# A change to a kernel

A Trainium2 kernel in raw Bass. Each change is traced through the code before it is run; then its result is given, and at the end why.

## The inputs

The reference program's inputs, by name, type and shape:

~~~text
L0_attn_a_x: float32 [4, 1024, 128]
L0_attn_a_Wqkv: float32 [128, 384]
L0_attn_a_bqkv: float32 [384]
L0_attn_a_Wout: float32 [128, 128]
L0_attn_a_bout: float32 [128]
L0_attn_b_Wqkv_w: float32 [384, 128]
L0_attn_b_Wqkv_b: float32 [384]
L0_attn_b_out_w: float32 [128, 128]
L0_attn_b_out_b: float32 [128]
L0_attn_b_distance_decay: float32 [1]
L0_ffn_norm_w: float32 [128]
L0_ffn_w_macro: float32 [4, 128]
L0_ffn_w_micro: float32 [4, 2, 128]
L0_ffn_w1: float32 [8, 256, 128]
L0_ffn_w2: float32 [8, 128, 256]
L1_attn_a_W_qkvb: float32 [3088, 128]
L1_attn_a_W_o: float32 [128, 1024]
L1_attn_a_ln_g: float32 [128]
L1_attn_a_ln_b: float32 [128]
L1_ffn_base_w: float32 [128, 128]
L1_ffn_base_b: float32 [128]
L1_ffn_lora_A: float32 [128, 8]
L1_ffn_lora_B: float32 [8, 8, 128]
L1_ffn_router_w: float32 [8, 128]
L1_ffn_router_b: float32 [8]
~~~

## The kernel

This version passes the check below. Parts that the changes do not touch are left out, as marked.

~~~python
import math
from contextlib import ExitStack
import concourse.bass as bass
from concourse import mybir
ALU = mybir.AluOpType
ACT = mybir.ActivationFunctionType
F32 = mybir.dt.float32
BF16 = mybir.dt.bfloat16
I32 = mybir.dt.int32
AX = mybir.AxisListType.X
P = 128
D = 128
BATCH, SEQ = 4, 1024
TOK = BATCH * SEQ
TILES = TOK // P
TPB = SEQ // P
HEADS, HD = 16, 8
# ... lines 18 to 24 left out
    def sb(self, name, shape, dt=F32):
# ... lines 26 to 30 left out
def counter(engine, sem, base=0):
# ... lines 32 to 40 left out
def over_mid(ap, n):
    return ap.unsqueeze(1).to_broadcast([ap.shape[0], n, ap.shape[1]])
def layer_norm(nc, tag, X, XN, XT, ident, gain=None, shift=None, residual=None,
               beside=None):
    beside = beside or {}
    GROUP = 8
    STEPS = TILES // GROUP
    with ExitStack() as stack:
# ... lines 49 to 66 left out
        def _(dve):
            link = counter(dve, step_done)
            link(dve.memset(eps[:], LN_EPS))
            def normalise_step(s):
                dve.wait_ge(std_ready, s + 1)
                link(dve.reciprocal(rstd[:, cut[s]], std[:, cut[s]]))
                for t in range(GROUP * s, GROUP * (s + 1)):
                    scaled = dve.tensor_scalar(XN[:, t, :], X[:, t, :], neg_mean[:, t:t + 1], rstd[:, t:t + 1],
                                               ALU.add, ALU.mult)
                if gain is not None:
# ... lines 77 to 79 left out
                    scaled = dve.tensor_tensor(XN[:, c, :], XN[:, c, :], over_mid(shift, GROUP), ALU.add)
                scaled.then_inc(normed, 1)
# ... lines 82 to 89 left out
        def _(act):
            for s, c in enumerate(cut):
# ... lines 92 to 98 left out
                act.activation(std[:, c], var[:, c], ACT.Sqrt, bias=eps[:, 0:1],
                               scale=1.0 / D).then_inc(std_ready, 1)
# ... lines 101 to 136 left out
GH = 4
VW = 32
WIN = 2 * SEQ - P
def norm_and_project(nc, tag, X, w, V, parts_dram, scale, head_of, ident, safe, wide, operands, fetch,
                     damp=None, prepare=None):
    VERS = 1 if damp is None else 2
    UNITS = 2 * VERS
    RING = 2 * UNITS
    HALF_TILES = TPB // 2
    with ExitStack() as stack:
        kk = Kit(nc, stack)
        XN = kk.sb(f"{tag}_XN", [P, 2, TPB, D])
# ... lines 149 to 174 left out
        weights_in = kk.sem(f"{tag}_weights_in")
# ... lines 176 to 193 left out
        def _(pe):
# ... lines 195 to 201 left out
            def project(s, which):
                pe.wait_ge(xt_out, s + 1)
                if s >= 1:
                    pe.wait_ge(biased, (s - 1) * UNITS + which + 1)
# ... lines 206 to 226 left out
            pe.wait_ge(weights_in, 1)
            project(0, 0)
            project(0, 1)
            for s in range(BATCH):
                more = s + 1 < BATCH
# ... lines 232 to 243 left out
        def _(dve):
# ... lines 245 to 260 left out
            def take(s, which):
# ... lines 262 to 264 left out
                dve.wait_ge(projected, 2 * s + which + 1)
                dve.tensor_scalar(full[:, x % RING, :], qk_ps[:, which, :], w["b_qk"][:, which:which + 1],
                                  scale if which == 0 else 1.0, ALU.add, ALU.mult).then_inc(biased, 1)
# ... lines 268 to 292 left out
            dve.wait_ge(weights_in, 1)
# ... lines 294 to 322 left out
        def _(act):
            def spread(s):
# ... lines 325 to 331 left out
                act.activation(std[:, cut[s]], var[:, cut[s]], ACT.Sqrt, bias=eps[:, 0:1],
                               scale=1.0 / D).then_inc(std_ready, 1)
            def keep_turned(s):
                act.wait_ge(turned, s + 1)
                if s >= 2:
                    act.wait_ge(v_done, 2 * (s - 1))
                act.copy(XT[:, s % 2, :], turned_ps[:, :, :].rearrange("p t q -> p (t q)")).then_inc(xt_out, 1)
# ... lines 339 to 344 left out
            def square_of(s, which):
# ... lines 346 to 348 left out
                act.activation(squares[:, which, :], full[:, x % RING, :], ACT.Square).then_inc(squared, 1)
# ... lines 350 to 356 left out
            if prepare:
                act.wait_ge(weights_in, 1)
                prepare(act).then_inc(prepared, 1)
# ... lines 360 to 380 left out
        def _(sp):
            fetch(sp)
            sp.sem_inc(weights_in, 1)
            for s in range(BATCH):
                for part, done in enumerate((part1, part2, part3)):
                    for i in range(UNITS):
                        x = s * UNITS + i
                        v, which = divmod(i, 2)
                        slot = 2 - part if which else part
                        sp.wait_ge(done, x + 1)
                        sp.dma_start(parts_dram[v, which, :, slot * HD:(slot + 1) * HD, s * SEQ:(s + 1) * SEQ],
                                     parts[:, x % RING, part, :]).then_inc(stored[x % RING], 16)
# ... lines 393 to 414 left out
        half, hs, at = hg % 2, slice(hg * GH, (hg + 1) * GH), bass.ds(b * SEQ, SEQ)
# ... lines 416 to 441 left out
def attend(nc, tag, V, operands, parts_dram, tables, op, out_all, ident):
    QT = TPB
    UNITS = QT * GH
# ... lines 445 to 447 left out
    with ExitStack() as stack:
# ... lines 449 to 471 left out
        exped = k.sem(f"{tag}_exped")
# ... lines 473 to 478 left out
        inverted = k.sem(f"{tag}_inverted")
# ... lines 480 to 483 left out
        def _(sp):
            sp.wait_ge(operands.loaded[0], operands.all_in)
            with sp.Fori(0, HEADS // GH) as hg:
                with sp.Fori(0, BATCH // 2) as bp:
                    for half in range(2):
                        sp.wait_ge(group_done, hg * 4 + bp * 2 + (half + 1))
                        for rows, which, order in ((q_rows, 0, Q_SLOTS), (k_rows, 1, K_SLOTS)):
                            for n, slot in enumerate(order):
                                src = parts_dram[0, which, :, slot * HD:(slot + 1) * HD].rearrange("h e t -> e h t")
                                sp.dma_start(
                                    rows[n * HD:(n + 1) * HD, half, :, :],
                                    src[:, bass.ds(hg * GH, GH), bass.ds(bp * (2 * SEQ) + half * SEQ, SEQ)],
                                ).then_inc(loaded[half], 16)
        @block.gpsimd
        def _(pool):
            pool.memset(zero[:, :], 0.0).then_inc(zero_set, 1)
            pool.wait_ge(zero_set, 1)
            with pool.Fori(0, HEADS // GH) as hg:
                if tables.get("per_group"):
                    for j in range(GH):
# ... lines 504 to 506 left out
                        pool.tensor_tensor(table[:, j, :], tables["distance"][:, :],
                                           tables["slopes"][:, bass.ds(hg * GH + j, 1)].to_broadcast([P, WIN]),
                                           ALU.mult).then_inc(table_set, 1)
                with pool.Fori(0, BATCH // 2) as bp:
                    for half in range(2):
                        g = hg * 4 + bp * 2
                        pool.wait_ge(group_done, g + (half + 1))
                        src = V[:, bass.ds(bp * (2 * TPB) + half * TPB, TPB), bass.ds(hg * (GH * HD), GH * HD)]
                        pool.tensor_copy(v_cols[:, half, :, :, 0:HD],
                                         src.rearrange("p t (h e) -> p t h e", e=HD)).then_inc(v_set, 1)
# ... lines 517 to 521 left out
        def _(pe):
            pe.sem_inc(group_done, 2)
            with pe.Fori(0, HEADS // GH) as hg:
                with pe.Fori(0, BATCH // 2) as bp:
                    for half in range(2):
# ... lines 527 to 537 left out
                        def turn(n):
                            pe.wait_ge(exped, g * UNITS + (n + 1))
# ... lines 540 to 580 left out
                        pe.sem_inc(group_done, 1)
        @block.vector
        def _(dve):
            if tables.get("per_group"):
                dve.sem_inc(tables["free"], 1)
            with dve.Fori(0, HEADS // GH) as hg:
# ... lines 587 to 589 left out
                with dve.Fori(0, BATCH // 2) as bp:
                    for half in range(2):
# ... lines 592 to 598 left out
                        def norm(qt):
                            dve.wait_ge(o_turned, g * QT + (qt + 1))
                            heads = ot_ps[:, 0:P].rearrange("p (h e) -> p h e", e=VW)
                            dve.reciprocal(inv_sum[:, qt, :], heads[:, :, HD]).then_inc(inverted, 1)
                            dve.wait_ge(inverted, g * QT + (qt + 1))
                            dst = out_all[:, bass.ds(bp * (2 * TPB) + (half * TPB + qt), 1),
                                          bass.ds(hg * (GH * HD), GH * HD)]
                            dve.tensor_tensor(dst.rearrange("p o (h e) -> p (o h) e", e=HD),
                                              heads[:, :, 0:HD], over(inv_sum[:, qt, :], HD),
                                              ALU.mult).then_inc(normed, 1)
                        for n in range(UNITS):
# ... lines 610 to 616 left out
                            dve.tensor_tensor_reduce(out=probs[:, n % RING, :], in0=s_ps[:, n % 2, :], in1=t,
                                                     scale=1.0, scalar=-3e38, op0=op, op1=ALU.max,
# ... lines 619 to 627 left out
                if tables.get("per_group"):
                    dve.wait_ge(maxed, (hg + 1) * (BATCH * UNITS))
                    dve.sem_inc(tables["free"], 1)
        @block.scalar
        def _(act):
            with act.Fori(0, HEADS // GH) as hg:
                with act.Fori(0, BATCH // 2) as bp:
                    for half in range(2):
# ... lines 636 to 647 left out
                        for n in range(UNITS):
                            act.wait_ge(negated, g * UNITS + (n + 1))
                            act.activation(probs[:, n % RING, :], probs[:, n % RING, :], ACT.Exp,
                                           bias=neg_max[:, n:n + 1]).then_inc(exped, 1)
                            if n >= 1:
                                right(n - 1)
                            if n % GH == 2 and n > GH:
                                take_sum(n // GH - 1)
                        right(UNITS - 1)
                        take_sum(QT - 1)
def attend_transposed(nc, tag, V, operands, joined, ident, table=None, slopes=None, span=None, X=None, w_out=None,
                      b_out=None, kept=None):
    by_dve = table is not None
    HG = HEADS // GH
    JT = TPB
    UNITS = JT * GH
# ... lines 664 to 670 stand in the diff
        return (hg * UNITS + n) % SLOTS
    def part(h, J, c):
        lo, hi = span(h, J)
        lo, hi = max(lo, c * BANK), min(hi, (c + 1) * BANK)
        return (lo, hi) if lo < hi else None
    EARLY = 2 * (BATCH - 1)
    KNOWN = (HG - 1) * GH * HD
    FINISHED = (0, 1, 2, 3, EARLY, 4, 5, EARLY + 1)
    def result(n):
        b, half = divmod(n % EARLY, 2)
        return s_ps[:, b, half * BANK:(half + 1) * BANK]
    with ExitStack() as stack:
# ... lines 683 to 685 left out
        warm = k.sb(f"{tag}_warm", [P, 1])
        taken = k.sb(f"{tag}_taken", [P, 2, SEQ])
        dense = k.sb(f"{tag}_dense", [P, SEQ * HEADS // P])
        inverse = k.sb(f"{tag}_inverse", [P, SEQ])
        w_last = k.sb(f"{tag}_w_last", [P, D])
        spreader = k.sb(f"{tag}_spreader", [P, P])
        update = k.sb(f"{tag}_update", [P, 2, 4, D])
        s_ps = k.ps(f"{tag}_s_ps", [P, SLOTS, SEQ])
# ... lines 694 to 696 left out
        exped = k.sem(f"{tag}_exped")
# ... lines 698 to 701 left out
        moved = [k.sem(f"{tag}_moved{half}") for half in range(2)]
        sums_kept = [k.sem(f"{tag}_sums_kept{half}") for half in range(2)]
        gathered = k.sem(f"{tag}_gathered")
        inverted = k.sem(f"{tag}_inverted")
        inverse_kept = k.sem(f"{tag}_inverse_kept")
        spread = k.sem(f"{tag}_spread")
        biased_x = k.sem(f"{tag}_biased_x")
        scaled = k.sem(f"{tag}_scaled")
# ... lines 710 to 720 left out
        MOVES = 16 * GH
        sums_dram, inverse_dram = kept
        @block.sync
        def _(sp):
            def move(b, hg, past=0):
                sp.wait_ge(o_out, b * (2 * HG) + (2 * hg + 6 - past * 2 * HG))
                at = bass.ds(b * SEQ - past * SEQ, SEQ)
                for j in range(GH):
                    to = slice((hg * GH + j) * HD, (hg * GH + j + 1) * HD)
                    sp.dma_start(joined[to, at], taken[VW * j:VW * j + HD, hg % 2, :]).then_inc(moved[hg % 2], 16)
                sp.dma_start(sums_dram[bass.ds(b * HEADS + (hg * GH - past * HEADS), GH), :],
                             taken[HD:P:VW, hg % 2, :]).then_inc(sums_kept[hg % 2], 16)
            def of_batch(kept, b, n=HEADS):
                return kept[bass.ds(b * HEADS - HEADS, n), :]
            def gather(b, last=0):
                sp.wait_ge(sums_kept[0], b * 32)
                sp.wait_ge(sums_kept[1], b * 32 - last * 16)
                n = HEADS - last * GH
# ... lines 739 to 745 stand in the diff
            def spread_out(b, last=0):
                sp.wait_ge(inverse_kept, b * 16)
                n = HEADS - last * GH
# ... lines 749 to 755 stand in the diff
                    if not (final and hg == HG):
                        ahead(b, hg)
                    if hg >= 2:
                        move(b, hg - 2)
                    elif not first:
                        move(b, HG - 1, 1)
                    if not first and hg >= 2:
                        (gather, keep, spread_out)[hg - 2](b)
            batch(0, True, False)
            with sp.Fori(1, BATCH - 1) as b:
                batch(b, False, False)
            sp.wait_ge(w_cleared, 1)
            source = ident if w_out is None else w_out
            for j in range(GH):
                sp.dma_start(w_last[VW * j:VW * j + HD, :], source[KNOWN + HD * j:KNOWN + HD * (j + 1), :]).then_inc(w_in, 16)
            batch(BATCH - 1, False, True)
            gather(BATCH, 1)
            keep(BATCH, 1)
            spread_out(BATCH, 1)
        @block.gpsimd
        def _(pool):
# ... lines 777 to 791 stand in the diff
                pool.wait_ge(update_out, n + 1)
                x = X[:, 4 * n:4 * n + 4, :]
                pool.tensor_tensor(x, x, update[:, n % 2, :, :], ALU.add).then_inc(updated, 1)
        @block.tensor
        def _(pe):
            pe.sem_inc(summed, 2)
            def scores(hg, n, b):
                J, j = divmod(n, GH)
                half = hg % 2
                if n == 0:
                    pe.wait_ge(loaded[half], b * (HG // 2 * operands.all_in) + (hg // 2 + 1) * operands.all_in)
                at = hg * UNITS + n
                back = at - SLOTS if at >= SLOTS else max(m for m in range(-SLOTS, 0) if slot(0, m + NB) == slot(0, at))
                pe.wait_ge(exped, b * NB + (back + 1 + SLOTS))
                for c in range(2):
                    if not part(hg * GH + j, J, c):
                        continue
                    left, right = part(hg * GH + j, J, c)
# ... lines 810 to 814 left out
            def sum_up(hg, J, c, b):
                if J == 0:
                    pe.wait_ge(o_out, b * (2 * HG) + (2 * hg + 3 + c))
                if c == 0:
                    if J == 0:
                        pe.wait_ge(v_set, b * HG + (hg + 1))
                    pe.wait_ge(exped, b * NB + (hg * UNITS + GH * (J + 1) + SLOTS))
                for j in range(GH):
                    h = hg * GH + j
                    meets = [i for i in range(JT) if part(h, i, c)]
                    if J not in meets:
                        continue
                    left, right = part(h, J, c)
                    seen = part(h, J - 1, c)[1] if J > meets[0] else left
# ... lines 829 to 838 left out
            def batch(b, first, final):
                for hg in range(HG):
                    for n in range(UNITS):
                        m = n + SLOTS
                        if m < UNITS:
                            scores(hg, m, b)
                        elif hg + 1 < HG:
                            scores(hg + 1, m - UNITS, b)
                        elif not final:
                            scores(0, m - UNITS, b + 1)
                        if n % GH == GH - 1:
                            sum_up(hg, n // GH, 0, b)
                        if n % GH == 1:
                            if n > GH:
                                sum_up(hg, n // GH - 1, 1, b)
                            elif hg:
                                sum_up(hg - 1, JT - 1, 1, b)
                            elif not first:
                                sum_up(HG - 1, JT - 1, 1, b - 1)
                if final:
                    sum_up(HG - 1, JT - 1, 1, b)
            for n in range(SLOTS):
                scores(0, n, 0)
            batch(0, True, False)
            with pe.Fori(1, BATCH - 1) as b:
                batch(b, False, False)
            batch(BATCH - 1, False, True)
            def finish(n):
                if n < EARLY:
                    pe.wait_ge(scaled, n // 2 + 1)
                    pe.wait_ge(exped, BATCH * NB + SLOTS)
                else:
                    pe.wait_ge(scaled, BATCH)
                    pe.wait_ge(divided, n - EARLY + 1)
                    pe.wait_ge(update_out, n - EARLY + 1)
                for t in range(4):
                    at = (4 * n + t) * P
                    to = result(n)[:, t * P:(t + 1) * P]
                    if n >= EARLY:
                        pe.matmul(to, joined[0:KNOWN, at:at + P], (ident if w_out is None else w_out)[0:KNOWN, :],
                                  start=True, stop=False)
                        last = pe.matmul(to, taken[:, (HG - 1) % 2, at - (BATCH - 1) * SEQ:at - (BATCH - 1) * SEQ + P],
                                         w_last[:, :], start=False, stop=True)
                    elif w_out is None:
                        last = pe.transpose(to, joined[:, at:at + P], ident)
                    else:
                        last = pe.matmul(to, joined[:, at:at + P], w_out, start=True, stop=True)
                last.then_inc(projected, 1)
            def spread_sums(c):
                pe.wait_ge(o_out, BATCH * (2 * HG) + (3 + c))
                pe.matmul(o_ps[:, c, :], spreader[:, :],
                          taken[:, (HG - 1) % 2, c * BANK:(c + 1) * BANK], start=True, stop=True).then_inc(sums_spread, 1)
# ... lines 891 to 898 left out
        def _(act):
            act.sem_inc(exped, SLOTS)
            act.activation(warm[:, :], ident[:, 0:1], ACT.Exp)
            def batch(b):
                for hg in range(HG):
                    for n in range(UNITS):
                        J, j = divmod(n, GH)
                        lo, hi = span(hg * GH + j, J)
                        act.wait_ge(adjusted if by_dve else scored, b * NB + (hg * UNITS + n + 1))
                        if j == 0:
                            act.wait_ge(summed, b * (HG * JT) + (hg * JT + J + 1))
                        act.activation(probs[:, J % 2, j, lo:hi], s_ps[:, slot(hg, n), lo:hi], ACT.Exp).then_inc(exped, 1)
            with act.Fori(0, BATCH) as b:
                batch(b)
            for n in range(EARLY):
                act.wait_ge(projected, FINISHED.index(n) + 1)
# ... lines 915 to 918 left out
        def _(dve):
            dve.sem_inc(o_out, 4)
            def take_sums(b, hg, c):
                if c == 0:
                    dve.wait_ge(left_summed, b * HG + (hg + 1))
                    if hg >= 2 or not isinstance(b, int) or b:
                        dve.wait_ge(moved[hg % 2], b * (2 * MOVES) + hg // 2 * MOVES)
                        dve.wait_ge(sums_kept[hg % 2], b * 32 + hg // 2 * 16)
                else:
                    dve.wait_ge(summed, b * (HG * JT) + (hg * JT + JT + 2))
                dst = taken[:, hg % 2, c * BANK:(c + 1) * BANK]
                dve.tensor_copy(dst, o_ps[:, c, :]).then_inc(o_out, 1)
            def adjust(b, hg, n):
                J, j = divmod(n, GH)
                lo, hi = span(hg * GH + j, J)
                side = J // (JT // 2)
                left, right = max(lo, side * SIDE), min(hi, (side + 1) * SIDE)
                dve.wait_ge(scored, b * NB + (hg * UNITS + n + 1))
                at = SEQ - P - J * P
                near, held = table[:, at + left:at + right], s_ps[:, slot(hg, n), left:right]
                if slopes is None:
                    ins = dve.tensor_tensor(held, held, near, ALU.mult)
                else:
                    h = hg * GH + j
# ... lines 943 to 959 stand in the diff
                dve.tensor_tensor(x, x, result(n).rearrange("p (t d) -> p t d", d=D), ALU.add)
            def divide(c):
                dve.wait_ge(sums_spread, c + 1)
                held = taken[:, (HG - 1) % 2, c * BANK:(c + 1) * BANK]
                dve.reciprocal(o_ps[:, c, :], o_ps[:, c, :]).then_inc(spread_inverted, 1)
                dve.wait_ge(spread_inverted, c + 1)
                dve.tensor_tensor(held, held, o_ps[:, c, :], ALU.mult).then_inc(divided, 1)
            def batch(b, first, final):
# ... lines 968 to 982 stand in the diff
                        if n in TAKE_AT:
                            c = TAKE_AT.index(n)
                            if hg:
# ... lines 986 to 1003 stand in the diff
                dve.wait_ge(biased_x, BATCH)
            for c in range(2):
                divide(c)
            for n in range(EARLY, EARLY + 2):
                add(n)
def turn_heads(nc, tag, out, joined, ident, X, b_out):
    with ExitStack() as stack:
        k = Kit(nc, stack)
        t_ps = k.ps(f"{tag}_t_ps", [P, 2, 4, P])
# ... lines 1013 to 1025 left out
        def _(act):
            for s in range(STEPS):
                act.wait_ge(turned, s + 1)
                act.copy(joined[:, 4 * P * s:4 * P * (s + 1)],
                         t_ps[:, s % 2, :, :].rearrange("p t q -> p (t q)")).then_inc(copied, 1)
        @block.vector
        def _(dve):
            for s in range(STEPS):
                x = X[:, 4 * s:4 * s + 4, :]
                dve.tensor_tensor(x, x, over_mid(b_out, 4), ALU.add)
def project_out(nc, tag, joined, w_out, X):
    with ExitStack() as stack:
# ... lines 1038 to 1043 left out
        def _(pe):
            for s in range(STEPS):
                for t in range(4):
                    at = (4 * s + t) * P
                    last = pe.matmul(y_ps[:, s, t, :], joined[:, at:at + P], w_out, start=True, stop=True)
# ... lines 1049 to 1055 left out
def alibi_slopes():
    start = 2.0 ** (-2.0 ** (-(math.log2(HEADS) - 3)))
    return [start ** i for i in range(HEADS)]
class Constants:
    def __init__(self, k, upper, bias_dram, kept_sums):
        self.kept_sums = kept_sums
        self.v_cols = upper.sb("v_cols", [P, 2, TPB, GH, VW])
        self.slopes = upper.sb("slopes", [P, HEADS])
# ... lines 1064 to 1069 left out
    def scratch(self, k):
        self.slope_of = k.sb("slope_of", [HEADS, 1])
        self.diagonal = k.sb("slope_diagonal", [HEADS, HEADS])
        self.size = k.sb("bias_size", [HEADS, SEQ])
        self.rest = k.sb("bias_rest", [HEADS, SEQ])
        self.rows = k.sb("bias_rows_sb", [HEADS, 4, SEQ], BF16)
    def count(self, pool):
        half = SEQ // 2
# ... lines 1078 to 1085 left out
    def make(self, dve, ident, ident_ready):
# ... lines 1087 to 1092 left out
        link(dve.memset(self.v_cols[:, :, :, :, HD:HD + 1], 1.0))
        dve.wait_ge(ident_ready, 2)
        link(dve.tensor_tensor(self.diagonal[:, :], self.slopes[0:HEADS, :], ident[0:HEADS, 0:HEADS], ALU.mult))
# ... lines 1096 to 1098 left out
        link(dve.tensor_scalar(self.size[:, :], self.away[0:HEADS, :], self.slope_of[:, 0:1], None, ALU.mult))
# ... lines 1100 to 1110 left out
def attention_layer(nc, tag, X, w, ident, operands, head_of, fetch, attend_all, safe, damp=None, prepare=None):
    with ExitStack() as stack:
# ... lines 1113 to 1115 left out
        norm_and_project(nc, f"{tag}_qkv", X, w, V, operands.parts_dram, 1.0 / math.sqrt(HD), head_of, ident, safe,
                         wide, operands, fetch, damp, prepare)
        joined = k.sb(f"{tag}_joined", [P, TOK])
        attend_all(wide, V, joined)
# ... lines 1120 to 1128 left out
def alibi_attention(nc, tag, X, w, ident, parts_dram, const, head_of, fetch):
    with ExitStack() as stack:
# ... lines 1131 to 1133 left out
        def attend_all(wide, V, joined):
            def direct():
                attend_transposed(nc, f"{tag}_direct", V, operands, joined, ident, table=const.distance,
                                  slopes=const.slopes, span=alibi_span, X=X, w_out=w["out"], b_out=w["b_out"], kept=const.kept_sums)
            def general():
                with ExitStack() as inner:
# ... lines 1140 to 1143 left out
                    turn_heads(nc, f"{tag}_turn", out, joined, ident, X, w["b_out"])
                    project_out(nc, f"{tag}_out", joined, w["out"], X)
            choose(nc, wide, direct, general)
        attention_layer(nc, tag, X, w, ident, operands, head_of, fetch, attend_all, SAFE_BAND_SCORE)
def decay_attention(nc, tag, X, w, ident, parts_dram, const, head_of, fetch):
    with ExitStack() as stack:
# ... lines 1150 to 1155 left out
        def make_tables(act):
# ... lines 1157 to 1160 left out
            act.activation(table[:, 0, :], table[:, 0, :], ACT.Exp, scale=rate[:, 0:1])
            return act.activation(damp[:, :], damp[:, :], ACT.Exp, scale=rate[:, 0:1])
        def attend_all(wide, V, joined):
            def direct():
                attend_transposed(nc, f"{tag}_direct", V, operands, joined, ident, table=table[:, 0, :],
                                  X=X, w_out=w["out"], b_out=w["b_out"], kept=const.kept_sums)
            def general():
                with ExitStack() as inner:
                    out = Kit(nc, inner).sb(f"{tag}_heads", [P, TILES, D])
                    attend(nc, f"{tag}_att", V, operands, parts_dram, {"buffer": table}, ALU.mult, out, ident)
                    turn_heads(nc, f"{tag}_turn", out, joined, ident, X, w["b_out"])
                    project_out(nc, f"{tag}_out", joined, w["out"], X)
# ... lines 1173 to 1175 left out
def centred_attention(nc, tag, X, ident, parts_dram, shift_dram, const, head_of):
    with ExitStack() as stack:
        k = Kit(nc, stack)
        XN = k.sb(f"{tag}_XN", [P, TILES, D])
# ... lines 1180 to 1182 left out
        joined = k.sb(f"{tag}_joined", [P, TOK])
        attend_transposed(nc, f"{tag}_att", XN, operands, joined, ident, X=X, kept=const.kept_sums)
def norm_and_centre(nc, tag, X, XN, parts_dram, shift_dram, head_of, operands, ident):
    with ExitStack() as stack:
# ... lines 1187 to 1217 left out
        joined = k.sem(f"{tag}_joined")
# ... lines 1219 to 1227 left out
        def _(pe):
# ... lines 1229 to 1236 left out
            for s in range(BATCH):
# ... lines 1238 to 1240 left out
                if s >= 2:
                    pe.wait_ge(joined, s - 1)
# ... lines 1243 to 1247 left out
        def _(dve):
# ... lines 1249 to 1270 left out
            def join(s):
                dve.wait_ge(norm_done, s + 1)
                link(dve.tensor_reduce(longest[:, s:s + 1], norm[:, s % 2, :], AX, ALU.max))
                dve.scalar_tensor_tensor(out=norm[:, s % 2, :], in0=norm[:, s % 2, :], scalar=longest[:, s:s + 1],
                                         in1=norm_ps[:, s % 2, :], op0=ALU.mult, op1=ALU.add).then_inc(joined, 1)
# ... lines 1276 to 1289 left out
        def _(act):
            def spread(s):
# ... lines 1292 to 1298 left out
                act.activation(std[:, cut[s]], var[:, cut[s]], ACT.Sqrt, bias=eps[:, 0:1],
                               scale=1.0 / D).then_inc(std_ready, 1)
# ... lines 1301 to 1317 left out
            def norms(s):
# ... lines 1319 to 1321 left out
                act.activation(norm[:, s % 2, :], norm_ps[:, s % 2, :], ACT.Sqrt).then_inc(norm_done, 1)
            def shifts(s):
                act.wait_ge(joined, s + 1)
# ... lines 1325 to 1329 left out
            for s in range(BATCH):
# ... lines 1331 to 1337 left out
                if s + 2 < BATCH:
                    spread(s + 2)
            shifts(BATCH - 1)
        @block.gpsimd
        def _(pool):
            pool.memset(operands.v_cols[:], 0.0).then_inc(v_cleared, 1)
            pool.wait_ge(v_cleared, 1)
            pool.memset(operands.v_cols[:, :, :, :, HD:HD + 1], 1.0)
# ... lines 1346 to 1350 left out
        def _(sp):
# ... lines 1352 to 1354 left out
            for s in range(BATCH):
                for part, done in enumerate((part1, part2, part3)):
                    sp.wait_ge(done, s + 1)
                    for which in range(2):
                        slot = 2 - part if which else part
                        sp.dma_start(parts_dram[0, which, :, slot * HD:(slot + 1) * HD, s * SEQ:(s + 1) * SEQ],
                                     parts[:, s % 2, part, :]).then_inc(parts_stored[s % 2], 16)
# ... lines 1362 to 1381 left out
def mixture(nc, tag, X, Z, w, ident, fetch):
    UP_BANKS = 2
    NC = LOOPS * CHUNKS
    with ExitStack() as stack:
# ... lines 1386 to 1394 left out
        warm = k.sb(f"{tag}_warm", [P, 1])
# ... lines 1396 to 1424 left out
        exped = k.sem(f"{tag}_exped")
# ... lines 1426 to 1436 left out
        inverted = k.sem(f"{tag}_inverted")
        before_set = k.sem(f"{tag}_before_set")
        weights_in = k.sem(f"{tag}_weights_in")
        block = stack.enter_context(nc.Block())
        def over_chunks(engine, chunk):
            with engine.Fori(0, CHUNKS // 2 - 1) as i:
                chunk(i * 2, 0, False, True)
                chunk(i * 2 + 1, 1, False, True)
            with engine.Fori(CHUNKS // 2 - 1, NC // 2 - 1) as i:
# ... lines 1446 to 1450 left out
        def _(sp):
            fetch(sp)
            sp.sem_inc(weights_in, 1)
        @block.gpsimd
        def _(pool):
# ... lines 1456 to 1459 left out
            with pool.Fori(0, CHUNKS) as m:
                pool.wait_ge(z_added, m * CT + (LOOPS * TILES + CT))
                x = X[:, bass.ds(m * CT, CT), :]
                pool.tensor_tensor(x, x, Z[:, bass.ds(m * CT + LOOPS * TILES, CT), :], ALU.add)
        @block.tensor
        def _(pe):
            pe.sem_inc(down_done, CT)
# ... lines 1467 to 1479 left out
            def chunk(n, half, final, more):
# ... lines 1481 to 1484 left out
                for t in range(CT):
# ... lines 1486 to 1495 left out
                    if t == 0 and not final:
                        turn(n + 1)
                    if t == 1 and not final:
                        gates(n + 1, 1 - half)
            turn(0)
            pe.wait_ge(weights_in, 1)
# ... lines 1502 to 1504 left out
        def _(act):
            act.sem_inc(silu_done, UP_BANKS)
            act.sem_inc(zt_out, 1)
            def spread_of_x(m):
                act.wait_ge(mean_ready, m + 1)
                for t in range(CT):
                    last = act.activation(square[:, t, :], X[:, bass.ds(m * CT + t, 1), :].rearrange("p o d -> p (o d)"),
                                          ACT.Square, bias=neg_mean[:, t:t + 1], accum_out=var[:, t:t + 1])
                last.then_inc(squared, 1)
# ... lines 1514 to 1527 stand in the diff
            def chunk(n, half, final, more):
                act.wait_ge(down_done, n * CT + CT)
                for f in range(FT):
                    act.wait_ge(up_done, n * FT + (f + 1))
# ... lines 1532 to 1541 stand in the diff
            LINKS = 29
            dve.sem_inc(down_out, 2)
            dve.sem_inc(logits_out, 1)
            dve.sem_inc(z_added, TILES)
            dve.memset(eps[:, 0:1], RMS_EPS).then_inc(chain, 1)
            dve.memset(eps[:, 1:2], LN_EPS).then_inc(chain, 1)
            dve.wait_ge(chain, 2)
            def chunk_rows(m):
                return Z[:, bass.ds(m * CT, CT), :]
            def means_of_x(m):
                x = X[:, bass.ds(m * CT, CT), :]
                dve.tensor_reduce(neg_mean[:, :], x, AX, ALU.add).then_inc(mean_step, 1)
                dve.wait_ge(mean_step, m + 1)
                dve.tensor_scalar(neg_mean[:, :], neg_mean[:, :], -1.0 / D, None, ALU.mult).then_inc(mean_ready, 1)
            def layer_norm_of_x(m):
                dve.wait_ge(ln_std_ready, m + 1)
                dve.reciprocal(ln_std[:, :], ln_std[:, :]).then_inc(inverted, 1)
                dve.wait_ge(inverted, m + 1)
                for t in range(CT):
                    z, x = (a[:, bass.ds(m * CT + t, 1), :].rearrange("p o d -> p (o d)") for a in (Z, X))
                    last = dve.tensor_scalar(z, x, neg_mean[:, t:t + 1], ln_std[:, t:t + 1], ALU.add, ALU.mult)
                last.then_inc(ln_done, 1)
                dve.wait_ge(ln_done, m + 1)
# ... lines 1565 to 1568 left out
            def normalised(m, link):
                dve.wait_ge(std_ready, m + 1)
                link(dve.reciprocal(std[:, :], std[:, :]))
# ... lines 1572 to 1583 left out
            def gate_weights(m, half, link):
                dve.wait_ge(exped, m + 1)
# ... lines 1586 to 1589 left out
                link(dve.reciprocal(total[:, :, :], total[:, :, :]))
# ... lines 1591 to 1604 left out
                link(dve.reciprocal(pair[:, :], pair[:, :]))
# ... lines 1606 to 1608 left out
                link(dve.reciprocal(inv_best[:, :, :], inv_best[:, :, :]))
# ... lines 1610 to 1615 left out
            def mix(n, half, t):
# ... lines 1617 to 1624 left out
                now, then = (Z[:, bass.ds(at, 1), :].rearrange("p o d -> p (o d)") for at in (tile, tile + TILES))
                dve.tensor_tensor(then, now, mixed[:, :], ALU.add).then_inc(z_added, 1)
            def chunk(n, half, final, more):
                link = counter(dve, chain, n * LINKS + (2 + LINKS))
                if final:
# ... lines 1630 to 1632 left out
                mean_square(n + 1, link)
                if more:
                    means_of_x(n + 2)
                normalised(n + 1, link)
                if more:
                    layer_norm_of_x(n + 2)
                mix(n, half, 0)
                shifted_logits(n + 1, link)
                mix(n, half, 1)
                mix(n, half, 2)
# ... lines 1643 to 1655 stand in the diff
            over_chunks(dve, chunk)
def moe_ffn(nc, tag, X, w, ident, fetch):
    with ExitStack() as stack:
        k = Kit(nc, stack)
        Z = k.sb(f"{tag}_Z", [P, (LOOPS + 1) * TILES, D])
        w["before"] = k.sb(f"{tag}_before", [P, GROUPS, GROUPS])[:, :, :]
        mixture(nc, f"{tag}_mix", X, Z[:, :, :], w, ident, fetch)
STEPS = BATCH
FH, FD = 16, 64
FW = FH * FD
# ... lines 1666 to 1685 left out
def stage_tokens(act, HT, ht, b):
    src = HT.rearrange("p (s t) -> p s t", s=STEPS)[:, :, bass.ds(b * P, P)]
    return act.copy(ht, src)
def dots(nc, tag, HT, w, kk, kq, sums, ident):
    FT8 = FW // P
    UNITS = 2 * STEPS
    BURSTS = 6
    BANKS = BURSTS // 2
    SLOTS = 4
# ... lines 1695 to 1708 left out
    with ExitStack() as stack:
# ... lines 1710 to 1712 left out
        low = k.sb(f"{tag}_low", [P, SLOTS, CHUNK])
        prods = k.sb(f"{tag}_prods", [P, 2, len(PRODUCTS), CHUNK])
        summed_sb = k.sb(f"{tag}_summed_sb", [P, BANKS, CHUNK])
        vec_ps = k.ps(f"{tag}_vec_ps", [P, SLOTS, BANK])
# ... lines 1717 to 1732 left out
        def _(pe):
            pe.wait_ge(ones_set, 5)
            def project(r, u):
# ... lines 1736 to 1739 left out
                pe.matmul(vec_ps[:, u % SLOTS, :], w["qkv"][:, at:at + P], HT[:, start:start + CHUNK], start=True,
                          stop=True).then_inc(projected, 1)
            def sum_burst(r, burst):
                (B, c), (bank, half) = divmod(r, FT8), divmod(burst, 2)
                if burst < 2:
                    pe.wait_ge(vec_out, r * UNITS + (4 * burst + 4 + SLOTS))
# ... lines 1746 to 1776 left out
            pe.wait_ge(vec_out, ROUNDS * UNITS + SLOTS)
# ... lines 1778 to 1780 left out
        def _(act):
# ... lines 1782 to 1786 left out
            for r in range(ROUNDS):
                for u in range(UNITS):
# ... lines 1789 to 1791 left out
                    act.activation(low[:, u % SLOTS, :], vec_ps[:, u % SLOTS, :], ACT.Relu,
                                   scale=-1.0).then_inc(negated, 1)
                    act.wait_ge(negated, n)
                    act.activation(low[:, u % SLOTS, :], low[:, u % SLOTS, :], ACT.Exp,
                                   scale=-1.0).then_inc(low_done, 1)
# ... lines 1797 to 1811 left out
        def _(dve):
            dve.sem_inc(vec_out, SLOTS)
            def take(r, u):
# ... lines 1815 to 1818 left out
                dve.scalar_tensor_tensor(out=vecs[:, r % 2, u, :], in0=vec_ps[:, u % SLOTS, :], scalar=0.0,
                                         in1=low[:, u % SLOTS, :], op0=ALU.max, op1=ALU.add).then_inc(vec_out, 1)
            def multiply(r, piece):
                kind, t, lo, hi = PIECES[piece]
                if piece == 0:
                    dve.wait_ge(vec_out, r * UNITS + (UNITS + SLOTS))
# ... lines 1825 to 1854 left out
def combine_values(nc, tag, H, HT, w, kk, kq, sums, ident):
    with ExitStack() as stack:
# ... lines 1857 to 1878 left out
        scaled = k.sem(f"{tag}_scaled")
# ... lines 1880 to 1887 left out
        def _(pe):
            pe.sem_inc(turned, 2)
            pe.sem_inc(attended, 2)
# ... lines 1891 to 1928 left out
        def _(act):
            act.sem_inc(v_out, 2)
            act.sem_inc(copied, 1)
# ... lines 1932 to 1947 left out
            act.activation(beta[:, :, :, :].rearrange("p s b h -> p (s b) h"), beta_ps[:, :, :], ACT.Exp,
                           scale=-1.0).then_inc(beta_exp, 1)
# ... lines 1950 to 1960 left out
        def _(dve):
            dve.sem_inc(mixed_done, STEPS)
            dve.sem_inc(added, 2)
# ... lines 1964 to 2000 left out
            def tile(b, half, first):
                def room(t):
                    dve.wait_ge(turned, b * STEPS + (t + 1))
                def weigh(t, prod):
                    dve.wait_ge(v_out, b * STEPS + (t + 3))
                    dve.tensor_tensor(heads(prod[:, :, :]), heads(v[:, half, 0:t + 1, :]), of_tile(b, t, t + 1),
                                      ALU.mult).then_inc(scaled, 1)
                    dve.wait_ge(scaled, b * 3 + t)
# ... lines 2009 to 2040 left out
def lora_ffn(nc, tag, X, w, ident, fetch):
    with ExitStack() as stack:
# ... lines 2043 to 2050 left out
        XN = k.sb(f"{tag}_XN", [P, TILES, D])
# ... lines 2052 to 2072 left out
        weights_in = k.sem(f"{tag}_weights_in")
# ... lines 2074 to 2077 left out
        exped = k.sem(f"{tag}_exped")
# ... lines 2079 to 2088 left out
        def _(sp):
            fetch(sp)
            sp.sem_inc(weights_in, 1)
        @block.gpsimd
        def _(pool):
            pool.wait_ge(weights_in, 1)
            assert LORA_SCALE == 2
            pool.tensor_tensor(w["lora_b"], w["lora_b"], w["lora_b"], ALU.add).then_inc(doubled, 1)
            for s, c in enumerate(cut):
                pool.wait_ge(normed, s + 1)
                pool.tensor_tensor(X[:, c, :], X[:, c, :], over_mid(w["base_b"], LN_TILES), ALU.add).then_inc(based, 1)
        @block.tensor
        def _(pe):
# ... lines 2102 to 2136 left out
            for g in range(FOURS):
                turn_x(g)
                if g == 1:
                    pe.wait_ge(weights_in, 1)
# ... lines 2141 to 2154 left out
        def _(act):
            def spread(s):
# ... lines 2157 to 2163 left out
                act.activation(std[:, cut[s]], var[:, cut[s]], ACT.Sqrt, bias=eps[:, 0:1],
                               scale=1.0 / D).then_inc(std_ready, 1)
# ... lines 2166 to 2169 left out
            def exponentials(h):
                act.wait_ge(shifted, h + 1)
                act.activation(logits[:, halves[h], :], logits[:, halves[h], :], ACT.Exp).then_inc(exped, 1)
# ... lines 2173 to 2195 left out
        def _(dve):
# ... lines 2197 to 2209 left out
            def shift(h):
                c = halves[h]
                dve.wait_ge(small_done, PER_HALF * (h + 1))
                dve.wait_ge(weights_in, 1)
# ... lines 2214 to 2216 left out
            def weigh(h):
                c = halves[h]
                dve.wait_ge(exped, h + 1)
# ... lines 2220 to 2257 left out
        for n, shape in names.items():
# ... lines 2259 to 2264 left out
def build(nc, t, out, stages=8, first=0):
    with ExitStack() as stack:
        k = Kit(nc, stack)
        X = k.sb("X", [P, TILES, D])
        ident = k.sb("ident", [P, P])
# ... lines 2270 to 2281 left out
        with ExitStack() as inner, nc.Block() as block:
# ... lines 2283 to 2295 left out
            def _(pool):
# ... lines 2297 to 2303 left out
                pool.affine_select(out=head_of[:, :], in_=head_of[:, :], compare_op=ALU.is_ge, fill=0.0,
                                   base=0, pattern=[[-HD, VW]], channel_multiplier=1).then_inc(head_of_set, 1)
                pool.wait_ge(head_of_set, 2)
                pool.affine_select(out=head_of[:, :], in_=head_of[:, :], compare_op=ALU.is_ge, fill=0.0,
                                   base=HD - 1, pattern=[[HD, VW]], channel_multiplier=-1).then_inc(head_of_set, 1)
# ... lines 2309 to 2372 left out
~~~

## The check

Each version is built for the chip and then run in the instruction-level simulator with its race detector on. The run must end, and the outputs must be finite and agree with the reference within bounds. A version can fail by a data race, a semaphore race, a deadlock, NaN or inf, wrong values, a read of memory that it has not written, or a refusal by the build. The simulator fills memory that was never written with NaN and refuses most reads of bytes that still belong to an earlier tile.

## Change 1, to the kernel above

~~~diff
--- before.py
+++ after.py
@@ -664,7 +664,8 @@
     NB = HG * UNITS
     SLOTS = 3
     TAKE_AT = (4, 7)
-    SCALE_AT = 24
+    LATER = 6
+    INVERT_AT = (22, 26)
     SIDE = SEQ // 2
     span = span or (lambda h, J: (0, SEQ))
     def slot(hg, n):
@@ -739,7 +740,7 @@
                 src = of_batch(sums_dram, b, n).rearrange("h (c t) -> (h c) t", c=P // HEADS)
                 sp.dma_start(dense[0:n * HD, :], src).then_inc(gathered, 16)
             def keep(b, last=0):
-                sp.wait_ge(inverted, b * 1)
+                sp.wait_ge(inverted, b * 2)
                 n = HEADS - last * GH
                 dst = of_batch(inverse_dram, b, n).rearrange("h (c t) -> (h c) t", c=P // HEADS)
                 sp.dma_start(dst, dense[0:n * HD, :]).then_inc(inverse_kept, 16)
@@ -749,7 +750,7 @@
                 src = of_batch(inverse_dram, b, n).unsqueeze(1).to_broadcast([n, HD, SEQ])
                 sp.dma_start(inverse[0:n * HD, :], src).then_inc(spread, 16)
             def ahead(b, hg):
-                sp.wait_ge(exped, b * NB + ((hg - 1) * UNITS + SLOTS))
+                sp.wait_ge(exped, b * NB + ((hg - 1) * UNITS + SLOTS + (LATER if hg == 1 else 0)))
                 operands.load(sp, hg % HG, b + hg // HG)
             def batch(b, first, final):
                 for hg in range(1, HG + 1):
@@ -777,15 +778,28 @@
             pool.memset(w_last[:, :], 0.0).then_inc(w_cleared, 1)
             pool.tensor_copy(spreader[:, :].rearrange("p (j e) -> p j e", e=VW),
                              ident[:, HD:P:VW].unsqueeze(2).to_broadcast([P, GH, VW])).then_inc(spreader_set, 1)
-            with pool.Fori(0, BATCH) as b:
+            def scale(b, last=0):
+                pool.wait_ge(moved[0], b * (2 * MOVES) + 2 * MOVES)
+                pool.wait_ge(moved[1], b * (2 * MOVES) + (2 - last) * MOVES)
+                pool.wait_ge(spread, b * 16 + 16)
+                n = (HEADS - last * GH) * HD
+                out = joined[0:n, bass.ds(b * SEQ, SEQ)]
+                pool.tensor_tensor(out, out, inverse[0:n, :], ALU.mult).then_inc(scaled, 1)
+            def batch(b, first):
                 for hg in range(HG):
                     pool.wait_ge(o_out, b * (2 * HG) + (2 * hg + 2))
                     src = V[:, bass.ds(b * TPB, TPB), hg * GH * HD:(hg + 1) * GH * HD]
                     pool.tensor_copy(v_cols[:, hg % 2, :, :, 0:HD],
                                      src.rearrange("p t (h e) -> p t h e", e=HD)).then_inc(v_set, 1)
-                if b_out is not None:
-                    x = X[:, bass.ds(b * TPB, TPB), :]
-                    pool.tensor_tensor(x, x, over_mid(b_out, TPB), ALU.add).then_inc(biased_x, 1)
+                    if hg == 0 and b_out is not None:
+                        x = X[:, bass.ds(b * TPB, TPB), :]
+                        pool.tensor_tensor(x, x, over_mid(b_out, TPB), ALU.add).then_inc(biased_x, 1)
+                if not first:
+                    scale(b - 1)
+            batch(0, True)
+            with pool.Fori(1, BATCH) as b:
+                batch(b, False)
+            scale(BATCH - 1, 1)
             if b_out is not None:
                 pool.wait_ge(biased_x, BATCH)
             for n in range(EARLY):
@@ -943,17 +957,12 @@
                     ins = dve.scalar_tensor_tensor(out=held, in0=near, scalar=slopes[:, h:h + 1], in1=held,
                                                    op0=ALU.mult, op1=ALU.add)
                 ins.then_inc(adjusted, 1)
-            def invert(b, last=0):
+            def invert(b, which, last=0):
                 n = (HEADS - last * GH) * HD
                 dve.wait_ge(gathered, b * 16 + 16)
-                dve.reciprocal(dense[0:n, :], dense[0:n, :]).then_inc(inverted, 1)
-            def scale(b, last=0):
-                dve.wait_ge(moved[0], b * (2 * MOVES) + 2 * MOVES)
-                dve.wait_ge(moved[1], b * (2 * MOVES) + (2 - last) * MOVES)
-                dve.wait_ge(spread, b * 16 + 16)
-                n = (HEADS - last * GH) * HD
-                out = joined[0:n, bass.ds(b * SEQ, SEQ)]
-                dve.tensor_tensor(out, out, inverse[0:n, :], ALU.mult).then_inc(scaled, 1)
+                half = dense.shape[1] // 2
+                part = dense[0:n, which * half:(which + 1) * half]
+                dve.reciprocal(part, part).then_inc(inverted, 1)
             def add(n):
                 dve.wait_ge(projected, FINISHED.index(n) + 1)
                 x = X[:, 4 * n:4 * n + 4, :]
@@ -968,15 +977,13 @@
                 for hg in range(HG):
                     if not by_dve:
                         if final and hg == HG - 1:
-                            scale(b - 1)
-                            invert(b, 1)
-                            scale(b, 1)
+                            invert(b, 0, 1)
+                            invert(b, 1, 1)
                         take_sums(b, hg, 0)
                         take_sums(b, hg, 1)
                         if hg == 1 and not first:
-                            invert(b - 1)
-                        if hg == HG - 1 and not first and not final:
-                            scale(b - 1)
+                            invert(b - 1, 0)
+                            invert(b - 1, 1)
                         continue
                     for n in range(UNITS):
                         adjust(b, hg, n)
@@ -986,18 +993,16 @@
                                 take_sums(b, hg - 1, c)
                             elif not first:
                                 take_sums(b - 1, HG - 1, c)
-                        if not first and n == SCALE_AT and hg == 1:
-                            invert(b - 1)
-                        if not first and n == SCALE_AT and hg == HG - 1:
-                            scale(b - 1)
-                            if final:
-                                invert(b, 1)
+                        if n in INVERT_AT:
+                            if not first and hg == 1:
+                                invert(b - 1, INVERT_AT.index(n))
+                            if final and hg == HG - 1:
+                                invert(b, INVERT_AT.index(n), 1)
             batch(0, True, False)
             with dve.Fori(1, BATCH - 1) as b:
                 batch(b, False, False)
             batch(BATCH - 1, False, True)
             if by_dve:
-                scale(BATCH - 1, 1)
                 take_sums(BATCH - 1, HG - 1, 0)
                 take_sums(BATCH - 1, HG - 1, 1)
             if b_out is not None:
@@ -1514,14 +1519,20 @@
                 act.wait_ge(squared, m + 1)
                 act.activation(ln_std[:, :], var[:, :], ACT.Sqrt, bias=eps[:, 1:2], scale=1.0 / D
                                ).then_inc(ln_std_ready, 1)
-            def prepare(m, half, more):
+            def root_of_square(m):
                 act.wait_ge(ms_ready, m + 1)
                 act.activation(std[:, :], ms[:, :], ACT.Sqrt, bias=eps[:, 0:1], scale=1.0 / D).then_inc(std_ready, 1)
-                if more:
-                    spread_of_x(m + 1)
+            def keep_turned(m, half):
                 act.wait_ge(turned, m + 1)
                 act.activation(ZT[:, half, :], turned_ps[:, :, :].rearrange("p t q -> p (t q)"), ACT.Copy,
                                scale=w["norm"]).then_inc(zt_out, 1)
+            def prepare(m, half, more):
+                root_of_square(m)
+                if more:
+                    spread_of_x(m + 1)
+                keep_turned(m, half)
+                exponentials(m)
+            def exponentials(m):
                 act.wait_ge(shifted, m + 1)
                 act.activation(exps[:, :, :], logits[:, :, :], ACT.Exp).then_inc(exped, 1)
                 act.activation(warm[:, :], eps[:, 0:1], ACT.Silu)
@@ -1532,10 +1543,13 @@
                     act.activation(hidden[:, f, :], up_ps[:, f % UP_BANKS, :], ACT.Silu).then_inc(silu_done, 1)
                 if not final:
                     prepare(n + 1, 1 - half, more)
+            act.activation(warm[:, :], ident[:, 0:1], ACT.Sqrt)
             spread_of_x(0)
+            root_of_square(0)
+            act.wait_ge(weights_in, 1)
+            keep_turned(0, 0)
             spread_of_x(1)
-            act.wait_ge(weights_in, 1)
-            prepare(0, 0, False)
+            exponentials(0)
             over_chunks(act, chunk)
         @block.vector
         def _(dve):
@@ -1643,13 +1657,14 @@
                 gate_weights(n + 1, 1 - half, link)
                 mix(n, half, 3)
                 assert link.count[0] == LINKS, link.count[0]
-            for m in range(2):
-                means_of_x(m)
-                layer_norm_of_x(m)
+            means_of_x(0)
+            layer_norm_of_x(0)
             link = counter(dve, chain, 2)
             mean_square(0, link)
+            means_of_x(1)
             normalised(0, link)
             shifted_logits(0, link)
+            layer_norm_of_x(1)
             dve.wait_ge(before_set, GROUPS)
             gate_weights(0, 0, link)
             assert link.count[0] == LINKS, link.count[0]
~~~

### Trace

1. Hunks in order.
   - Constants: `SCALE_AT` becomes `LATER = 6` and `INVERT_AT = (22, 26)`.
   - SP `keep`: waits `inverted` at `b * 2`.
   - SP `ahead`: the `exped` bound rises by 6 when `hg == 1`.
   - GpSimd: gains `scale` (reads `inverse`, rewrites `joined`, waits on `moved` and `spread`, signals `scaled`); the bias add moves to `hg == 0`; the loop is split.
   - VectorE: loses `scale`; `invert` works on column halves of `dense`.
   - VectorE batch: `invert` at n = 22 and 26, with the `scale` calls gone, in both the `by_dve` and the other arm.
   - Mixture, ScalarE: `prepare` is split and the start reordered.
   - Mixture, VectorE: the start is reordered.

2. Halves of `dense`. Its width is 1024*16/128 = 128, so the halves are columns 0:64 and 64:128. Each adds 1 to `inverted`. `keep(1)` waits for 2, `keep(4, 1)` for 8; batches 0, 1, 2 and 3 give 2 each. For b = 1, `invert(0, ·)` runs in VectorE batch 1 at hg = 1, after `gathered` reaches 16. The counts agree.

3. Could `ahead` with `LATER` deadlock? For hg = 1 it asks `exped` for b*NB + 3 + 6, which is six units of group 0. `adjust` n = 5 stands behind `take_sums(b - 1, 3, 0)` at n = 4. That one waits on `left_summed` and on `moved[1]` and `sums_kept[1]` from `move(b - 1, 1)`, all issued earlier by SP and PE. SP's own `move(b, HG - 1, 1)` comes after and is not needed for those six units. No cycle.

4. Is the new GpSimd operation legal, and can it block? `joined`, `inverse` and the output are all SBUF, and PSUM is not touched. In batch b the copies for hg 0 to 3 come first, then `scale(b - 1)`. It needs `spread` at b*16, issued by `spread_out(b)` after `move(b, 2)`. That waits for `o_out` at b*8 + 10 = 4 + b*8 + 6, so for `take_sums(b, 2, 1)`. This needs `v_set` only for groups up to 2, already copied. No deadlock.

5. Does `joined` have its bytes? `scale(b - 1)` waits for both `moved` semaphores at b*2*MOVES, so every row of batch b - 1 has landed. The last call covers 96 rows: `moved[1]` at 7*MOVES, since group 3 remains in `taken`. PE waits `scaled` at n // 2 + 1. This closes.

6. `inverse` is one tile, rewritten by each `spread_out`. What holds the next write until GpSimd has read the last? `spread_out` has one wait, `sp.wait_ge(inverse_kept, b * 16)`. In the old code VectorE did `scale(b - 1)` before the `invert` for the next rewrite, so `inverted` carried the order. Middle trip now: `spread_out(2)` against `scale(0)`. GpSimd runs `scale(0)` in batch 1, then the copy of batch 2, group 0, whose `v_set` PE awaits before the sums that VectorE takes in `take_sums(2, 0, ·)` at hg = 1, n = 4 and 7. Only at n = 22 does `invert(1, 0)` run. Each Q7 core does its share in order and an instruction completes when all cores are done, as the Trainium skill's GPSIMD page says, so the copy's completion implies the reads of `scale(0)`. The chain goes on through `inverted`, `keep` and `inverse_kept`. The middle trips close.

7. Last trip: `spread_out(BATCH, 1)` against `scale(2)`. GpSimd batch 3 ends with copy (3, 3) and then `scale(2)`, which waits `spread` at 48. After it stands only `scale(3, 1)`, and no copy follows whose `v_set` could carry its completion. SP does `move(3, 2)`, `spread_out(3)`, `w_last` being loaded earlier, then `gather(4, 1)`, `keep(4, 1)`, `spread_out(4, 1)`.

8. Every wait on that SP path: `sums_kept[0]` at 128, `sums_kept[1]` at 112, `inverted` at 8, `inverse_kept` at 64. `inverted` 7 and 8 come from `invert(3, 0, 1)` and `invert(3, 1, 1)` at hg = 3, n = 22 and 26. VectorE has awaited `gathered` 64, `scored`, `left_summed`, `moved`, `sums_kept` and `summed`. PE has at most awaited `v_set` 16, raised by the copy before `scale(2)`. None of these follows `scale(2)`, whose only signal is `scaled`, awaited by PE in `finish` after the batches. So the DMA into `inverse[0:96, :]` and the GpSimd read of `inverse[0:128, :]` are unordered.

9. Does SP even await the earlier DMA into `inverse`? It never waits on `spread`. The DMA of `spread_out(3)` and that of `spread_out(4, 1)` write the same 96 rows; the Trainium skill's DMA page says two DMAs are not ordered by sharing a queue, only by the completion semaphore. Both also raise `spread`. A gather, an inversion and a store lie between them. The other arm (`not by_dve`) also dropped `scale(b - 1)` before `invert(b, 0, 1)`, so it has the same gap.

10. Mixture start. ScalarE: `spread_of_x(0)`, `root_of_square(0)`, `keep_turned(0, 0)`, `spread_of_x(1)`, `exponentials(0)`. VectorE issues `means_of_x(1)` before `normalised(0, link)`, and `layer_norm_of_x(1)` after `shifted_logits(0, link)`. `spread_of_x(1)` gets `mean_ready` 2 in time, and `ln_std_ready` 2 does not depend on `exponentials(0)`. `neg_mean` is rewritten only after `layer_norm_of_x(0)` awaited `ln_done`. This closes. The bias add has disjoint X rows per batch and is awaited through `biased_x`.

11. Forecast: the wait that VectorE's program order supplied went with the removed `scale(b - 1)`. In the last batch nothing replaces it, on every schedule. The race detector should report the second DMA write of `inverse` against GpSimd's read or the earlier DMA. The shared `spread` count is a lesser candidate for a semaphore race.

Verdict before the run: it fails with a data race (chance of passing: 13 in 100).

### Result

The version failed with a data race.

~~~text
RaceCondition: Single-core race (core 0)
WRITE(a_direct_inverse) without proper synchronization with prior op READ(a_direct_inverse) which is Pool instruction #46, but this WRITE is only synchronized with Pool instructions through #45. The current op is SDMA packets on HWDGE queue of SP (qSPDynamicHW) engines 0,1,2,3,4,5,6,7,8,9,10,11 (#351 on engine 0).
Prior Instruction I-5318 :  PL TensorTensor out=[dt.float32@a_joined_set:R[Pool_tmp_5323][[4096, 128], [1, 1024]]] in=[dt.float32@a_joined_set:R[Pool_tmp_5323][[4096, 128], [1, 1024]], dt.float32@a_direct_inverse_set:[[1024, 128], [1, 1024]]] op=AluOpType.mult  update:S[a_direct_scaled]++1
Current Instruction I-5241 :  SP DMACopy wait:S[a_direct_inverse_kept]>=64 out=[dt.float32@a_direct_inverse_set:[[1024, 96], [1, 1], [1, 1024]]] in=[dt.float32@inverse_sums_set+49152:[[1024, 12], [0, 8], [1, 1024]]] queue=qSPDynamicHW mode=Copy oob_is_err=True cce_op=AluOpType.bypass single_packet=False ant_dge_precooked=False  update:S[a_direct_spread]+=16
~~~

## Trying a fix

Steps 7 and 8 found it: the WRITE is `spread_out(BATCH, 1)`, waiting only for `inverse_kept` at 64; the prior READ is Pool #46, `scale(2)`, while the order known reaches #45. A repair can carry `scaled` 3 to SP before this DMA, in both arms; step 6 closes the middle trips.

~~~diff
--- before.py
+++ after.py
@@ -773,4 +773,5 @@
             gather(BATCH, 1)
             keep(BATCH, 1)
+            sp.wait_ge(scaled, BATCH - 1)
             spread_out(BATCH, 1)
         @block.gpsimd
~~~

`scaled` at 3 follows the read in `scale(2)` and its wait for `spread` 48, so the DMA write, the earlier DMA and the shared count are all in order. `scale(2)` needs only moves and the spread that SP issued earlier, so no deadlock arises, and `scale(3, 1)` raises `scaled` only after the new wait. Both arms use this SP code. A fault hidden in the later layers or in the reordered mixture start remains the main risk. Chance of passing: 86 in 100.

The patched version passed the check.

The patched version passed the simulator's check; it was not run on a chip. The added wait cures the fault in both arms, which share the SP code; no run tested the mixture hunks alone. The forecast's "`scale(2)` needs only moves and the spread" is false: it stands behind copy (3, 3), which awaits `o_out` 32, raised by `take_sums(3, 1, 1)`. Still no cycle. Only the last spread's overlap with `scale(2)` is given up.

## Why change 1 failed

The rule is the race detector's: a write must be synchronized with the prior read of the same bytes, here by a chain of waits. Before the change VectorE ran `scale(b - 1)` in front of the `invert` for the next rewrite, so `inverted`, `keep` and `inverse_kept` carried the order. A chip could be harmed too: the Trainium skill says engines run in parallel and synchronize only through semaphores, so a late `scale(2)` would multiply batch 2 by batch 3's inverses.

The trace in hindsight. The forecast was right. Steps 7 and 8 decided it.

Step 4, "needs `v_set` only for groups up to 2", is false with a table: `take_sums(b, 2, 1)` follows `adjust` n = 7 of group 3. PE issues that score at n = 4, after `sum_up(3, 0, 0)` at n = 3 has awaited group 3's `v_set`. That copy also precedes `scale`, so no deadlock follows.

Step 7, "After it stands only `scale(3, 1)`", is false: the `updated` adds follow too, behind it.

Step 8's "Every wait on that SP path" leaves out two waits: `o_out` at 34 in `move(3, 2)` and `inverse_kept` at 48 in `spread_out(3)`. Neither follows `scale(2)`, so its conclusion stands.

In step 1, "in both the `by_dve` and the other arm" holds for the removed `scale` calls alone: the other arm inverts both halves in a row, outside the loop over n.

The two DMAs into `inverse` and their shared `spread`, of step 9, are ordered by the same wait too in the patched version: `scale(2)` awaits `spread` 48 before `scaled` reaches 3. Step 10 rested partly on left-out mixture lines.

To carry over. When a reader of a reused buffer moves to another engine, check, for the last trip as well as a middle one, which semaphore still carries that read's completion to the next write of the buffer.
